# A change to a kernel

A Trainium2 kernel in raw Bass. Each change is traced through the code before it is run; then its result is given, and at the end why.

## The inputs

From the reference program:

~~~python
kernel_name = 'mk_decoder_preln_d1_seqx_r8_756cb6'
~~~

The reference program's inputs, by name, type and shape:

~~~text
x: float32 [4, 256, 256]
ctx_1024: float32 [4, 256, 128]
L0_attn_Wq: float32 [256, 2048]
L0_attn_Wk: float32 [256, 2048]
L0_attn_Wv: float32 [256, 2048]
L0_attn_Wb: float32 [256, 16]
L0_attn_bb: float32 [16]
L0_attn_Wg: float32 [256, 2048]
L0_attn_Wo: float32 [2048, 256]
L0_attn_qconv_w: float32 [2048, 4]
L0_attn_qconv_b: float32 [2048]
L0_attn_kconv_w: float32 [2048, 4]
L0_attn_kconv_b: float32 [2048]
L0_attn_qn_w: float32 [128]
L0_attn_qn_b: float32 [128]
L0_attn_kn_w: float32 [128]
L0_attn_kn_b: float32 [128]
L0_xattn_Wq: float32 [128, 128]
L0_xattn_bq: float32 [128]
L0_xattn_Wk: float32 [128, 128]
L0_xattn_bk: float32 [128]
L0_ffn_gate_weight: float32 [16, 256]
L0_ffn_e_score_correction_bias: float32 [16]
L0_ffn_gate_w: float32 [16, 128, 256]
L0_ffn_up_w: float32 [16, 128, 256]
L0_ffn_down_w: float32 [16, 256, 128]
L0_ffn_sh_gate_w: float32 [256, 256]
L0_ffn_sh_up_w: float32 [256, 256]
L0_ffn_sh_down_w: float32 [256, 256]
~~~

## The kernel

This version passes the check below. Parts that the changes do not touch are left out, as marked.

~~~python
import math
from contextlib import ExitStack
import concourse.bass as bass
from concourse import mybir
F32 = mybir.dt.float32
F32R = mybir.dt.float32r
I32 = mybir.dt.int32
ALU = mybir.AluOpType
ACT = mybir.ActivationFunctionType
AX = mybir.AxisListType
P = 128
B, L, D = 4, 256, 256
T = B * L
TT = T // P
KT = D // P
N = 512
NCH = T // N
BPC = N // L
H = 16
G = 4
NG = H // G
# ... lines 22 to 26 left out
DW = L + P
# ... lines 28 to 45 left out
def c_scores(g, k):
    first = isinstance(g, int) and G * g + k < 2
    return c_project(g, k) + (0 if first else 2)
def c_outputs(g, k):
    return c_scores(g, k) + B
# ... lines 51 to 73 left out
def decoder_layer(nc, x_in, ctx_in, xw_in, xb_in, wb_in, bb_in, w_in, prm_in, wv_in, wo_in,
# ... lines 75 to 78 left out
    with ctx:
        def sb(name, cols, dt=F32, parts=P):
            return ctx.enter_context(nc.sbuf_tensor(name, [parts, cols], dt))
        def sem(name):
            return ctx.enter_context(nc.semaphore(name))
# ... lines 84 to 86 left out
        xT_hi = sb("xT_hi", KT * T, F32R)
        xT_lo = sb("xT_lo", KT * T, F32R)
        attT = sb("attT", KT * T)
# ... lines 90 to 95 left out
        wv_raw = sb("wv_raw", 2 * KT * PW)
        wv_hi = sb("wv_hi", 2 * KT * PW, F32R)
        wv_lo = sb("wv_lo", 2 * KT * PW, F32R)
# ... lines 99 to 115 left out
        stats = sb("stats", 16 * 6)
# ... lines 117 to 119 left out
        small = sb("small", 3 * TT)
        xb = sb("xbias", 2)
        xT = qk
        ctxT = raw[:, 0:T]
        xw = raw[:, T:T + 2 * P]
        qctx, kctx = attT[:, 0:T], attT[:, T:2 * T]
        att = gate[:, 0:2 * T]
        x_norm = values[:, 0:TT * D]
        wb = gate[:, 0:KT * H]
# ... lines 129 to 131 left out
        rw = obet[:, 0:KT * H]
# ... lines 133 to 140 left out
        more, same, before, tile_start = (raw[:, i * RT:(i + 1) * RT] for i in range(4))
        top8 = raw[:, 4 * RT:4 * RT + 8 * TT]
        rw_hi, rw_lo = wv_hi[:, 0:KT * H], wv_lo[:, 0:KT * H]
# ... lines 144 to 149 left out
        act_hi, act_lo = gated_hi[:, 0:T], gated_lo[:, 0:T]
        wb_hi, wb_lo = act_hi[:, 0:KT * H], act_lo[:, 0:KT * H]
        bank = [ctx.enter_context(nc.psum_tensor(f"bank{i}", [P, N], F32)) for i in range(8)]
# ... lines 153 to 158 stand in the diff
        ld_x = [sem(f"ld_x{i}") for i in range(NCH)]
        ld_w = [sem(f"ld_w{i}") for i in range(2)]
        ld_prm = [sem(f"ld_prm{i}") for i in range(G)]
# ... lines 162 to 165 left out
        c_full, c_drained = sem("c_full"), sem("c_drained")
# ... lines 167 to 171 left out
        p_full, p_added = sem("p_full"), sem("p_added")
# ... lines 173 to 176 left out
        ln_rstd, ln_norm_act, ln_norm_dve = sem("ln_rstd"), sem("ln_norm_act"), sem("ln_norm_dve")
        small_split = sem("small_split")
        ln_full, ln_out, ln_split = sem("ln_full"), sem("ln_out"), sem("ln_split")
        x_qk_full, x_qk_ready = sem("x_qk_full"), sem("x_qk_ready")
        x_energy, x_max, x_exp, x_recip = sem("x_energy"), sem("x_max"), sem("x_exp"), sem("x_recip")
        x_soft, x_attT_full, x_attT_ready = sem("x_soft"), sem("x_attT_full"), sem("x_attT_ready")
        x_mix_full, x_mixed = sem("x_mix_full"), sem("x_mixed")
# ... lines 184 to 197 left out
        def _(sp):
# ... lines 199 to 261 left out
            for g in range(NG - 1):
# ... lines 263 to 266 left out
            for k in (2, 3):
                step(NG - 1, k)
# ... lines 269 to 298 left out
        def _(pool):
            def split_low(g, k):
# ... lines 301 to 304 left out
                w = slice(s * 3 * D, (s + 1) * 3 * D)
                nc.gpsimd.tensor_tensor(w_lo[:, w], w_raw[:, w], w_hi[:, w].bitcast(F32),
                                        ALU.subtract).then_inc(w_lo_ready, 1)
            def low_values(pair, s):
                w = slice(s * N, (s + 1) * N)
# ... lines 310 to 312 left out
            def last_tap(g, k, some):
                for u in some:
                    pool.wait_ge(taps_done, units(g, k, 4, u + 1))
                    y = conv_of[k % 2][:, u * N:(u + 1) * N].rearrange("p (b t) -> p b t", b=BPC)[:, :, TAPS - 1:L]
                    r = tap0[:, u * N:(u + 1) * N].rearrange("p (b t) -> p b t", b=BPC)[:, :, 0:L - TAPS + 1]
                    nc.gpsimd.tensor_tensor(y, r, y, ALU.add).then_inc(conv_done, 1)
            def gated_low(g, k, c):
                cc = slice(k % G * T + c * N, k % G * T + (c + 1) * N)
# ... lines 321 to 323 left out
            def low_projection(pair, s):
                w = slice(s * 2 * D, (s + 1) * 2 * D)
# ... lines 326 to 328 left out
            pool.wait_ge(ln_rstd, NCH)
# ... lines 330 to 333 left out
            def low_shared(g, k):
# ... lines 335 to 337 left out
                elif has(g, k + 2):
# ... lines 339 to 359 left out
            for g in range(NG - 1):
# ... lines 361 to 364 left out
            for k in (2, 3):
                step(NG - 1, k)
            def gate_up_low(n, s):
                w = slice(s * 3 * D, s * 3 * D + 2 * D)
# ... lines 369 to 371 left out
            def down_low(n, s):
                w = slice(s * 3 * D + 2 * D, (s + 1) * 3 * D)
# ... lines 374 to 376 left out
            def weigh(n, s, first):
                for c in range(NCH):
                    pool.wait_ge(u_prod, (n - 1) * NCH + c + 1)
                    if not first:
                        pool.wait_ge(e_hi, (n - 2) * NCH + c + 1)
                        pool.wait_ge(e_lo, (n - 2) * NCH + c + 1)
                    cc = slice(c * N, (c + 1) * N)
                    nc.gpsimd.tensor_tensor(act_w[:, cc], prod[:, cc], wbc[:, s * T + c * N:s * T + (c + 1) * N],
                                            ALU.mult).then_inc(e_weighted, 1)
            pool.wait_ge(p_added, TT // 2)
# ... lines 387 to 406 left out
        def _(act):
            def half_norm(i, c):
                act.wait_ge(ln_rstd, NCH * i + c + 1)
                for t in (G * c, G * c + 1):
                    nc.scalar.activation(x_norm[:, t * D:(t + 1) * D], x[:, t * D:(t + 1) * D],
                                         ACT.Identity, scale=rstd[:, t:t + 1],
                                         bias=nmr[:, t:t + 1]).then_inc(ln_norm_act, 1)
            def half_out(i, c, dst):
                for kt in range(KT):
                    act.wait_ge(ln_full, (NCH * i + c) * KT + kt + 1)
                    nc.scalar.activation(dst[:, kt * T + c * N:kt * T + (c + 1) * N],
                                         bank[2 * c + kt][:, :], ACT.Copy).then_inc(ln_out, 1)
            def context_out(u):
                act.wait_ge(x_qk_full, u + 1)
                nc.scalar.activation(attT[:, u * N:(u + 1) * N], bank[4 + u][:, :], ACT.Identity,
# ... lines 422 to 424 left out
            def high(g, k):
                s = k % 2
                w = slice(s * 3 * D, (s + 1) * 3 * D)
# ... lines 428 to 431 left out
            def high_values(g, k):
                s = (k // 2 + 1) % 2
                w = slice(s * N, (s + 1) * N)
# ... lines 435 to 484 left out
            def gated_high(g, k, c):
                cc = slice(k % G * T + c * N, k % G * T + (c + 1) * N)
                act.wait_ge(c_drained, c_outputs(g, k) + (c + 1))
                nc.scalar.activation(gated_hi[:, cc], gated[:, c * N:(c + 1) * N],
                                     ACT.Copy).then_inc(gated_hi_ready, 1)
            def high_projection(pair, s):
                w = slice(s * 2 * D, (s + 1) * 2 * D)
# ... lines 492 to 498 left out
            for c in range(NCH):
                half_norm(0, c)
            context_out(2)
            for c in range(NCH):
                half_out(0, c, xT_hi)
# ... lines 504 to 506 left out
            for c in range(NCH):
                act.wait_ge(b_full, c + 1)
                nc.scalar.activation(betaT[:, c * N:(c + 1) * N], bank[2 + c][0:H, :], ACT.Sigmoid,
# ... lines 510 to 514 left out
            def shared_high(g, k):
                if k % 2:
                    high_projection(g * 2 + k // 2, k // 2)
                elif has(g, k + 2):
                    high_values(g, k)
            def context_exp(some):
# ... lines 521 to 527 stand in the diff
                act.wait_ge(x_recip, half + 1)
# ... lines 529 to 536 stand in the diff
            high(0, 2)
            silu(0, 1, (0,))
            first_taps(0, 1, (2,))
# ... lines 540 to 574 left out
            for g in range(NG - 1):
# ... lines 576 to 579 left out
            step(NG - 1, 2)
            g, k = NG - 1, 3
# ... lines 582 to 585 left out
            context_exp(range(G))
            def gate_up_high(n, s):
                act.wait_ge(ld_w[s], n * 8 + (8 * (H - 1 - s) + 16))
                act.wait_ge(e_full, n * 4 - 8)
                w = slice(s * 3 * D, s * 3 * D + 2 * D)
                nc.scalar.activation(w_hi[:, w], w_raw[:, w], ACT.Copy).then_inc(w_hi_ready, 1)
            def down_high(n, s):
                act.wait_ge(ld_w[s], n * 8 + (8 * (H - 1 - s) + 16))
# ... lines 594 to 601 stand in the diff
                    cc = slice(c * N, (c + 1) * N)
                    nc.scalar.activation(silu_g[:, cc], e_ring[2 * c][:, :], ACT.Silu).then_inc(g_silu, 1)
            def act_high(n, first):
                for c in range(NCH):
                    act.wait_ge(e_weighted, (n - 1) * NCH + c + 1)
                    if not first:
                        act.wait_ge(e_down, n - 1)
                    cc = slice(c * N, (c + 1) * N)
                    nc.scalar.activation(act_hi[:, cc], act_w[:, cc], ACT.Copy).then_inc(e_hi, 1)
# ... lines 611 to 631 stand in the diff
            gate_up_high(4, 1)
            act_high(2, False)
            down_high(3, 0)
# ... lines 635 to 638 left out
            def step(n, s, left=2):
                gate_silu(n, False)
# ... lines 641 to 647 left out
                    step(r * 2 + (3 + s), s)
            step(E_ALL - 1, 0, 1)
            step(E_ALL, 1, 0)
# ... lines 651 to 660 stand in the diff
                a = steps.did(nc.vector.scalar_tensor_tensor(
                    out=s_t[:, c], in0=s_dif[:, c], scalar=width / 4.0, in1=s_dif[:, c],
                    op0=ALU.mult, op1=ALU.mult))
                nc.vector.tensor_tensor(s_sum[:, c], me, mo, ALU.add)
                steps.after(a)
                a = steps.did(nc.vector.scalar_tensor_tensor(
                    out=s_var[:, c], in0=s_var[:, c], scalar=width * EPS, in1=s_t[:, c],
                    op0=ALU.add, op1=ALU.add))
                steps.after(a)
                a = steps.did(nc.vector.tensor_scalar(
                    s_y[:, c].bitcast(I32), s_var[:, c].bitcast(I32), -0.5,
                    RSQRT_SEED + 0.5 * math.log2(width) * 2 ** 23, ALU.mult, ALU.add))
                def square_times(factor):
                    steps.after(a)
                    b = steps.did(nc.vector.tensor_tensor(s_t[:, c], s_y[:, c], s_y[:, c], ALU.mult))
                    steps.after(b)
                    b = steps.did(nc.vector.scalar_tensor_tensor(
                        out=s_t[:, c], in0=s_t[:, c], scalar=factor / width, in1=s_var[:, c],
                        op0=ALU.mult, op1=ALU.mult))
                    steps.after(b)
                third = math.sqrt(3.0 / 8.0)
                square_times(third)
                a = steps.did(nc.vector.scalar_tensor_tensor(
                    out=s_t[:, c], in0=s_t[:, c], scalar=-10.0 / 3.0 * third, in1=s_t[:, c],
                    op0=ALU.add, op1=ALU.mult))
                steps.after(a)
                a = steps.did(nc.vector.scalar_tensor_tensor(
                    out=s_y[:, c], in0=s_t[:, c], scalar=15.0 / 8.0, in1=s_y[:, c],
                    op0=ALU.add, op1=ALU.mult))
                square_times(-0.5)
                a = steps.did(nc.vector.scalar_tensor_tensor(
                    out=rstd[:, c], in0=s_t[:, c], scalar=1.5, in1=s_y[:, c],
                    op0=ALU.add, op1=ALU.mult))
                steps.after(a)
                return nc.vector.scalar_tensor_tensor(
                    out=nmr[:, c], in0=s_sum[:, c], scalar=-0.5, in1=rstd[:, c],
                    op0=ALU.mult, op1=ALU.mult)
            def x_stats(t):
                return nc.vector.bn_stats(stats[:, 6 * t:6 * t + 6], x[:, t * D:(t + 1) * D])
            def half_norm(i, c):
                dve.wait_ge(ln_rstd, NCH * i + c + 1)
                for t in (G * c + 2, G * c + 3):
                    nc.vector.tensor_scalar(x_norm[:, t * D:(t + 1) * D], x[:, t * D:(t + 1) * D],
                                            rstd[:, t:t + 1], nmr[:, t:t + 1], ALU.mult,
                                            ALU.add).then_inc(ln_norm_dve, 1)
            def half_low(i, c):
                for kt in range(KT):
                    cc = slice(kt * T + c * N, kt * T + (c + 1) * N)
                    dve.wait_ge(ln_out, (NCH * i + c) * KT + kt + 1)
                    nc.vector.tensor_tensor(xT_lo[:, cc], bank[2 * c + kt][:, :], xT_hi[:, cc].bitcast(F32),
                                            ALU.subtract).then_inc(ln_split, 1)
            obet_zero = steps.did(nc.vector.memset(obetT, 0.0))
            a = steps.did(nc.vector.memset(dmask[:, :], 0.0))
            for t in range(TT):
                dve.wait_ge(ld_x[t // G], 16)
                ins = x_stats(t)
            steps.after(steps.did(ins))
            norm_factors(TT, D).then_inc(ln_rstd, NCH)
            for c in range(NCH):
                half_norm(0, c)
# ... lines 721 to 723 left out
            for b in range(B):
                nc.vector.tensor_copy(dm[:, b, 0:P], ident[:, :])
                ins = nc.vector.tensor_copy(dm[:, b, L:L + P], ident[:, :])
            ins.then_inc(dmask_ready, 1)
            for c in range(NCH):
                half_low(0, c)
            dve.wait_ge(small_split, 1)
            nc.vector.tensor_tensor(wb_lo, wb, wb_hi.bitcast(F32), ALU.subtract).then_inc(b_lo_ready, 1)
# ... lines 732 to 738 stand in the diff
                t = slice(G * half, G * (half + 1))
                nc.vector.reciprocal(small[:, 2 * TT:3 * TT][:, t], small[:, TT:2 * TT][:, t]).then_inc(x_recip, 1)
            bt_v = beta_tok[:, :].rearrange("p (t h) -> p t h", t=TT)
            def scale_values(at, h, s, units, first=0):
                for i, u in enumerate(units, first):
                    dve.wait_ge(c_full, at + (i + 1))
                    o = s * TT * PW + u * N
                    nc.vector.tensor_tensor(
# ... lines 747 to 749 left out
                        ALU.mult).then_inc(c_drained, 1)
            def head_decay(g, k):
                dve.wait_ge(ld["obet"], units(g, k, 16, 16))
                if not (isinstance(g, int) and G * g + k < 1):
                    dve.wait_ge(c_drained, c_scores(g, k - 1) + B)
                nc.vector.tensor_tensor_scan(decay[:, :], obet[:, :],
                                             dmask[:, :], 0.0, ALU.mult, ALU.add).then_inc(decay_ready, 1)
            def head_stats(g, k, some):
                for u in some:
                    dve.wait_ge(t_full, units(g, k, 8, u + 1))
                    for i in range(G):
                        t = u * G + i
                        ins = nc.vector.bn_stats(stats[:, 6 * t:6 * t + 6], t_ring[u][:, i * P:(i + 1) * P])
                    if u == 2 * NCH - 1:
                        ins.then_inc(stats_ready, 1)
            def head_factors(g, k):
# ... lines 766 to 768 left out
                norm_factors(2 * TT, P).then_inc(rstd_ready, 1)
            def taps(g, k, u):
# ... lines 771 to 773 left out
                for back in (1, 2):
                    y = conv_of[k % 2][:, u * N:(u + 1) * N].rearrange("p (b t) -> p b t", b=BPC)[:, :, back:L]
                    r = a_ring[u % 2][:, :].rearrange("p (b t) -> p b t", b=BPC)[:, :, 0:L - back]
                    ins = nc.vector.scalar_tensor_tensor(
                        out=y, in0=r, scalar=prm[:, o + 3 - back:o + 4 - back], in1=y,
                        op0=ALU.mult, op1=ALU.add)
# ... lines 780 to 783 left out
            def decayed(g, k, some):
                dve.wait_ge(decay_ready, units(g, k, 1, 1))
                for b in some:
                    dve.wait_ge(c_full, c_scores(g, k) + (b + 1))
                    bb_ = slice(b * DW, (b + 1) * DW)
                    nc.vector.tensor_tensor(probs[:, bb_], c_ring[b % 2][:, 0:DW], decay[:, bb_],
                                            ALU.mult).then_inc(c_drained, 1)
            def gated_out(g, k, c):
                dve.wait_ge(gate_drained, units(g, k, NCH, NCH))
                dve.wait_ge(c_full, c_outputs(g, k) + (c + 1))
                if not (isinstance(g, int) and G * g + k < 1):
                    dve.wait_ge(gated_lo_ready, units(g, k, NCH, c - 1))
                nc.vector.tensor_tensor(gated[:, c * N:(c + 1) * N], c_ring[c % 2][:, :],
                                        gate[:, k * T + c * N:k * T + (c + 1) * N],
                                        ALU.mult).then_inc(c_drained, 1)
            def add_projection(at, i, u):
                dve.wait_ge(c_full, at + (i + 1))
                xs = x[:, u * N:(u + 1) * N]
                nc.vector.tensor_tensor(xs, c_ring[u % 2][:, :], xs, ALU.add).then_inc(c_drained, 1)
# ... lines 803 to 808 left out
            nc.vector.tensor_scalar(ob[:, :, 1:L], bt[:, :, 1:L], -1.0, 1.0, ALU.mult,
                                    ALU.add).then_inc(obet_ready, 1)
            nc.vector.tensor_scalar(ob[:, :, L + 1:DW], bt[:, :, P + 1:L], -1.0, 1.0, ALU.mult,
                                    ALU.add).then_inc(obet_ready, 1)
# ... lines 813 to 815 left out
            nc.vector.tensor_copy(beta_tok[:, :], bank[2][:, 0:TT * H]).then_inc(b_tok_ready, 1)
# ... lines 817 to 825 left out
            def step(g, k):
                head_factors(g, k)
                if has(g, k - 1):
                    gated_out(*head(g, k - 1), 1)
# ... lines 830 to 855 left out
                gated_out(g, k, 0)
            step(0, 0)
            step(0, 1)
            for g in range(NG - 1):
# ... lines 860 to 863 left out
            step(NG - 1, 2)
            g, k = NG - 1, 3
            head_factors(g, k)
            gated_out(g, k - 1, 1)
            context_max(0)
            context_max(1)
            head_decay(g, k)
# ... lines 871 to 904 stand in the diff
                    dve.wait_ge(g_silu, (n - 1) * NCH + c + 1)
                    if not first:
                        dve.wait_ge(e_weighted, (n - 2) * NCH + c + 1)
                    cc = slice(c * N, (c + 1) * N)
                    nc.vector.tensor_tensor(prod[:, cc], e_ring[2 * c + 1][:, :], silu_g[:, cc],
                                            ALU.mult).then_inc(u_prod, 1)
            def act_low(n):
                for c in range(NCH):
                    dve.wait_ge(e_hi, (n - 1) * NCH + c + 1)
                    cc = slice(c * N, (c + 1) * N)
                    nc.vector.tensor_tensor(act_lo[:, cc], act_w[:, cc], act_hi[:, cc].bitcast(F32),
                                            ALU.subtract).then_inc(e_lo, 1)
            def by_tile(ap):
                return ap.rearrange("p (t e) -> p t e", t=TT)
            def spread(ap, n):
                return ap.unsqueeze(2).broadcast_to([P, TT, n])
            def op(*instructions):
# ... lines 922 to 927 stand in the diff
            op(nc.vector.tensor_tensor(by_tile(choice), by_tile(score),
                                       rb.unsqueeze(1).broadcast_to([P, TT, E_ROUTED]), ALU.add))
            c4 = choice.rearrange("p (q e) -> p e q", e=EPG)
# ... lines 931 to 935 left out
            op(nc.vector.tensor_tensor(top, hi1, hi2, ALU.max),
               nc.vector.tensor_tensor(sec, hi1, hi2, ALU.min),
# ... lines 938 to 944 stand in the diff
            m4, s4 = (a.rearrange("p (t e f) -> p t e f", t=TT, e=EG) for a in (more, same))
            lower = tie.rearrange("p (e f) -> p e f", e=EG).unsqueeze(1).broadcast_to([P, TT, EG, EG])
# ... lines 947 to 949 left out
            op(nc.vector.tensor_tensor(m4, m4, s4, ALU.add))
            op(nc.vector.tensor_reduce(by_tile(gmask), m4, op=ALU.add, axis=AX.X))
            op(nc.vector.tensor_scalar(gmask, gmask, TOPK_GROUP - 0.5, None, ALU.is_lt))
            u_times(1, True, (1,))
# ... lines 954 to 956 left out
            op(nc.vector.tensor_scalar(gmask, gmask, -VERY_NEGATIVE, VERY_NEGATIVE, ALU.mult, ALU.add))
            op(nc.vector.tensor_tensor(k4, k4, gm4, ALU.add))
            act_low(1)
            u_times(2, chunks=(0,))
# ... lines 961 to 968 left out
            op(nc.vector.tensor_reduce(above, by_tile(more), op=ALU.add, axis=AX.X),
               nc.vector.tensor_tensor_scan(before, tile_start, same, 0.0, ALU.mult, ALU.add))
            u_times(2, chunks=(1,))
            op(nc.vector.tensor_tensor(by_tile(before), by_tile(before), spread(above, E_ROUTED), ALU.add))
# ... lines 973 to 978 stand in the diff
            op(nc.vector.tensor_scalar(dn, dn, 1e-20, None, ALU.add))
            op(nc.vector.reciprocal(dn, dn))
# ... lines 981 to 987 stand in the diff
                    act_low(r * 2 + (3 + s))
            for u in range(TT // 2):
                dve.wait_ge(y_full, u + 1)
                xs = x[:, u * N:(u + 1) * N]
                nc.vector.tensor_tensor(xs, y_acc[u][:, :], xs, ALU.add).then_inc(y_added, 1)
        @block.tensor
        def _(pe):
            def mm(o, l, r, start, stop):
                return nc.tensor.matmul(o, l, r, start=start, stop=stop)
# ... lines 997 to 1000 left out
            def half_transpose(i, c):
                pe.wait_ge(ln_norm_act, 2 * (NCH * i + c + 1))
                pe.wait_ge(ln_norm_dve, 2 * (NCH * i + c + 1))
                for kt in range(KT):
                    for j in range(G):
                        t = c * G + j
                        ins = nc.tensor.transpose(bank[2 * c + kt][:, j * P:(j + 1) * P],
                                                  x_norm[:, t * D + kt * P:t * D + (kt + 1) * P], ident[:, :])
                    ins.then_inc(ln_full, 1)
            def context_qk(u):
                pe.wait_ge(ld["ctx"], 48)
                s, c = divmod(u, NCH)
                mm(bank[4 + u][:, :], xw[:, s * P:(s + 1) * P], ctxT[:, c * N:(c + 1) * N],
# ... lines 1014 to 1018 left out
            for c in range(NCH):
                half_transpose(0, c)
            context_qk(3)
# ... lines 1022 to 1039 stand in the diff
                        t = c * G + j
                        ins = nc.tensor.transpose(bank[i % 2][:, j * P:(j + 1) * P],
                                                  att[:, t * L + nt * P:t * L + (nt + 1) * P], ident[:, :])
                    ins.then_inc(x_attT_full, 1)
            def beta_logits():
                pe.wait_ge(b_lo_ready, 1)
                for c in range(NCH):
                    for kt in range(KT):
                        w = slice(kt * H, (kt + 1) * H)
                        ins = mm3(bank[2 + c][0:H, :], wb_hi[:, w], wb_lo[:, w],
                                  xs_(xT_hi, kt, c * N, (c + 1) * N), xs_(xT_lo, kt, c * N, (c + 1) * N),
                                  kt == 0, kt == KT - 1)
                    ins.then_inc(b_full, 1)
            def beta_tokens():
                pe.wait_ge(b_ready, NCH)
                for t in range(TT):
                    ins = nc.tensor.transpose(bank[2][:, t * H:(t + 1) * H], betaT[:, t * P:(t + 1) * P],
# ... lines 1057 to 1060 left out
            def values_of(at, s, units, split, first=0):
                pe.wait_ge(wv_lo_ready, split)
                for i, u in enumerate(units, first):
                    if not (isinstance(at, int) and at + i < 2):
                        pe.wait_ge(c_drained, at + (i - 1))
                    for j in range(2):
                        t = 2 * u + j
                        for kt in range(KT):
                            w = slice(s * N + kt * PW, s * N + (kt + 1) * PW)
                            ins = mm3(c_ring[i % 2][:, j * PW:(j + 1) * PW], xs_(xT_hi, kt, t * P, (t + 1) * P),
                                      xs_(xT_lo, kt, t * P, (t + 1) * P), wv_hi[:, w], wv_lo[:, w],
                                      kt == 0, kt == KT - 1)
                    ins.then_inc(c_full, 1)
            def project_in(g, k, what, chunks=range(NCH)):
# ... lines 1075 to 1077 left out
                for c in chunks:
# ... lines 1079 to 1081 left out
                    elif not (isinstance(g, int) and G * g + k < 1):
                        pe.wait_ge(gate_drained, units(g, k - 1, NCH, u + 1))
                    for kt in range(KT):
                        o = s * 3 * D + what * D + kt * P
                        ins = mm3(a_ring[c % 2][:, :], w_hi[:, o:o + P], w_lo[:, o:o + P],
                                  xs_(xT_hi, kt, c * N, (c + 1) * N), xs_(xT_lo, kt, c * N, (c + 1) * N),
                                  kt == 0, kt == KT - 1)
# ... lines 1089 to 1108 left out
            def scores(g, k, some):
                for b in some:
                    pe.wait_ge(t_drained, units(g, k, 8, 7 + b // BPC))
                    pe.wait_ge(c_drained, c_scores(g, k) + (b - 1))
                    q0, k0 = b * L, T + b * L
                    mm(c_ring[b % 2][:, 0:L], qk[:, k0:k0 + P], qk[:, q0:q0 + L], True, True)
                    mm(c_ring[b % 2][:, L:DW], qk[:, k0 + P:k0 + L], qk[:, q0 + P:q0 + L],
                       True, True).then_inc(c_full, 1)
            def outputs(g, k, some):
                for c in some:
                    pe.wait_ge(c_drained, c_outputs(g, k) + (c - 1))
                    for i in range(BPC):
                        b = c * BPC + i
                        v = (k // 2) * TT * PW + 2 * b * PW + (k % 2) * P
                        v0, v1 = values[:, v:v + P], values[:, v + PW:v + PW + P]
                        o = c_ring[c % 2]
                        mm(o[:, i * L:(i + 1) * L], v0, probs[:, b * DW:b * DW + L], True, False)
                        ins = mm(o[:, i * L + P:(i + 1) * L], v1, probs[:, b * DW + L:(b + 1) * DW], False, True)
                    ins.then_inc(c_full, 1)
            def project_out(g, k, some):
# ... lines 1129 to 1131 left out
                for i in some:
                    pe.wait_ge(c_drained, c_project(g, k) + (i - 1))
                    for j in range(2):
                        t = 4 * (k % 2) + 2 * i + j
                        for h in range(2):
                            hh = 2 * s + h
                            gt, w = slice(hh * T + t * P, hh * T + (t + 1) * P), slice(hh * D, (hh + 1) * D)
                            ins = mm3(c_ring[i][:, j * D:(j + 1) * D], gated_hi[:, gt], gated_lo[:, gt],
                                      wo_hi[:, w], wo_lo[:, w], h == 0, h == 1)
# ... lines 1141 to 1147 stand in the diff
                for j in range(2):
                    t = 2 * u + j
                    o = p_acc[u][:, j * D:(j + 1) * D]
                    gt, w = slice(hh * T + t * P, hh * T + (t + 1) * P), slice(hh * D, (hh + 1) * D)
                    if h == 0:
                        mm3(o, gated_hi[:, gt], gated_lo[:, gt], wo_hi[:, w], wo_lo[:, w], j == 0, False,
                            loose=True)
                    else:
                        ins = nc.tensor.matmul(o, gated[:, t * P:(t + 1) * P], wo_raw[:, D:2 * D],
                                               start=False, stop=True, skip_group_check=True)
                        if j:
                            ins.then_inc(p_full, 1)
            pe.wait_ge(ln_split, KT)
            project_in(0, 0, 0, (0,))
            pe.wait_ge(ln_split, KT * NCH)
# ... lines 1163 to 1176 left out
            def step(g, k):
# ... lines 1178 to 1208 left out
                outputs(g, k, (0,))
# ... lines 1210 to 1212 left out
                outputs(g, k, (1,))
            step(0, 0)
            step(0, 1)
            for g in range(NG - 1):
# ... lines 1217 to 1220 left out
            step(NG - 1, 2)
            g, k = NG - 1, 3
            energies(0)
            project_out(g, k, (0,))
            energies(1)
            to_features(g, k, (0, 1))
            project_out(g, k, (1,))
            to_features(g, k, (2, 3))
# ... lines 1229 to 1249 stand in the diff
                        for nt in range(KT):
                            ins = mm(bank[4 + u][:, i * D:(i + 1) * D],
                                     xT[:, nt * T + t * P:nt * T + (t + 1) * P],
# ... lines 1253 to 1258 stand in the diff
                    w = slice(kt * H, (kt + 1) * H)
                    ins = mm3(bank[4 + c][0:E_ROUTED, :], rw_hi[:, w], rw_lo[:, w],
                              xs_(xT_hi, kt, c * N, (c + 1) * N), xs_(xT_lo, kt, c * N, (c + 1) * N),
                              kt == 0, kt == KT - 1)
                ins.then_inc(r_full, 1)
            def gate_up(n, s, first=False, chunks=range(NCH)):
                pe.wait_ge(w_lo_ready, n + H)
                for c in chunks:
                    for j in range(2):
                        if not first:
                            pe.wait_ge(g_silu if j == 0 else u_prod, (n - 2) * NCH + c + 1)
                        for kt in range(KT):
                            o = s * 3 * D + j * D + kt * P
                            ins = mm3(e_ring[2 * c + j][:, :], w_hi[:, o:o + P], w_lo[:, o:o + P],
                                      xs_(xT_hi, kt, c * N, (c + 1) * N), xs_(xT_lo, kt, c * N, (c + 1) * N),
                                      kt == 0, kt == KT - 1)
                        ins.then_inc(e_full, 1)
            def down(n, s, first, last):
                if not (isinstance(n, int) and n <= E_SHARED):
                    pe.wait_ge(down_lo_ready, n - E_SHARED)
                o = s * 3 * D + 2 * D
                for t in range(TT):
                    if t % G == 0:
                        pe.wait_ge(e_lo, (n - 1) * NCH + t // G + 1)
                    tt = slice(t * P, (t + 1) * P)
                    ins = mm3(y_acc[t // 2][:, (t % 2) * D:(t % 2 + 1) * D], act_hi[:, tt], act_lo[:, tt],
                              w_hi[:, o:o + D], w_lo[:, o:o + D], first and t % 2 == 0, last, loose=True)
                    if last and t % 2:
# ... lines 1287 to 1308 stand in the diff
            for c in range(NCH):
                for j in range(G):
                    t = c * G + j
                    ins = nc.tensor.transpose(e_ring[2 + c][0:E_ROUTED, j * P:(j + 1) * P],
                                              weight[:, t * E_ROUTED:(t + 1) * E_ROUTED], ident[:, :])
# ... lines 1314 to 1320 stand in the diff
                for s in range(2):
                    gate_up(r * 2 + (5 + s), s)
                    down(r * 2 + (4 + s), 1 - s, False, False)
            down(E_ALL, 1, False, True)
def kernel(**inputs):
# ... lines 1326 to 1329 left out
    def tiles(w):
        return w.reshape(KT, P, -1).transpose(1, 0, 2)
    def tokens(v):
        return v.reshape(TT, P, D).transpose(1, 0, 2).reshape(P, TT * D)
    heads = [tiles(a[f"L0_attn_{n}"]).reshape(P, KT, H, P).transpose(2, 0, 1, 3) for n in ("Wq", "Wk", "Wg")]
# ... lines 1335 to 1342 left out
    wv = tiles(a["L0_attn_Wv"]).reshape(P, KT, NP, PW).transpose(2, 0, 1, 3).reshape(NP, P, KT * PW)
    wo = a["L0_attn_Wo"].reshape(NP, 2, P, D).transpose(0, 2, 1, 3).reshape(NP, P, 2 * D)
    def up(w):
        return w.reshape(-1, P, KT, P).transpose(0, 3, 2, 1).reshape(-1, P, D)
# ... lines 1347 to 1352 left out
    arrays = {
# ... lines 1354 to 1357 left out
        "wb": tiles(a["L0_attn_Wb"]).reshape(P, KT * H),
        "bb": a["L0_attn_bb"].reshape(H, 1),
        "w": np.concatenate([wh, we]), "prm": prm, "wv": wv, "wo": wo,
        "rw": tiles(a["L0_ffn_gate_weight"].T).reshape(P, KT * E_ROUTED),
# ... lines 1362 to 1373 left out
    return got.reshape(P, TT, D).transpose(1, 0, 2).reshape(B, L, D)
~~~

## The check

Each version is built for the chip and then run in the instruction-level simulator with its race detector on. The run must end, and the outputs must be finite and agree with the reference within bounds. A version can fail by a data race, a semaphore race, a deadlock, NaN or inf, wrong values, a read of memory that it has not written, or a refusal by the build. The simulator fills memory that was never written with NaN and refuses most reads of bytes that still belong to an earlier tile.

## Change 1, to the kernel above

~~~diff
--- before.py
+++ after.py
@@ -153,6 +153,7 @@
         a_ring, t_ring, c_ring = bank[0:2], bank[2:6], bank[6:8]
         e_ring, y_acc = bank[0:4], bank[4:8]
         p_acc = bank[2:6]
+        energy = (bank[0], bank[1], bank[0], bank[6])
         att_units = (0, NCH, 1, NCH + 1)
         ld = {n: sem("ld_" + n) for n in
               ("const", "tie", "ctx", "beta", "router", "obet", "wo", "obet_rows", "route_rows", "out")}
@@ -521,7 +522,7 @@
                 for t in some:
                     act.wait_ge(x_max, 2 * (t // 2) + 2)
                     nc.scalar.activation(att[:, t * L:(t + 1) * L],
-                                         bank[t // 2 % 2][:, (t % 2) * L:(t % 2 + 1) * L], ACT.Exp,
+                                         energy[t // 2][:, (t % 2) * L:(t % 2 + 1) * L], ACT.Exp,
                                          bias=small[:, t:t + 1],
                                          accum_out=small[:, TT + t:TT + t + 1]).then_inc(x_exp, 1)
             def context_soft(half):
@@ -529,8 +530,8 @@
                 for t in range(half * G, (half + 1) * G):
                     nc.scalar.activation(att[:, t * L:(t + 1) * L], att[:, t * L:(t + 1) * L], ACT.Copy,
                                          scale=small[:, 2 * TT + t:2 * TT + t + 1]).then_inc(x_soft, 1)
-            def context_att():
-                for i, u in enumerate(att_units):
+            def context_att(half):
+                for i, u in enumerate(att_units[2 * half:2 * half + 2], 2 * half):
                     act.wait_ge(x_attT_full, i + 1)
                     nc.scalar.activation(attT[:, u * N:(u + 1) * N], bank[i % 2][:, :],
                                          ACT.Copy).then_inc(x_attT_ready, 1)
@@ -594,8 +595,8 @@
                 act.wait_ge(e_down, n - 2)
                 w = slice(s * 3 * D + 2 * D, (s + 1) * 3 * D)
                 nc.scalar.activation(w_hi[:, w], w_raw[:, w], ACT.Copy).then_inc(down_hi_ready, 1)
-            def gate_silu(n, first):
-                for c in range(NCH):
+            def gate_silu(n, first, chunks=range(NCH)):
+                for c in chunks:
                     act.wait_ge(e_full, (n - 1) * 4 + 2 * c + 1)
                     if not first:
                         act.wait_ge(u_prod, (n - 2) * NCH + c + 1)
@@ -611,21 +612,26 @@
             act.wait_ge(ld["router"], 32)
             nc.scalar.activation(rw_hi, rw, ACT.Copy).then_inc(small_split, 1)
             context_soft(0)
-            context_exp(range(G, TT))
+            context_exp((4, 5))
+            context_att(0)
+            half_norm(1, 0)
+            context_exp((6, 7))
+            half_out(1, 0, xT)
             context_soft(1)
-            context_att()
-            for i, dst in ((1, xT), (2, xT_hi)):
-                for c in range(NCH):
-                    half_norm(i, c)
-                for c in range(NCH):
-                    half_out(i, c, dst)
+            context_att(1)
+            half_norm(1, 1)
+            half_out(1, 1, xT)
+            for c in range(NCH):
+                half_norm(2, c)
+                half_out(2, c, xT_hi)
             for c in range(NCH):
                 act.wait_ge(r_full, c + 1)
                 nc.scalar.activation(scoreT[:, c * N:(c + 1) * N], bank[4 + c][0:E_ROUTED, :],
                                      ACT.Sigmoid).then_inc(r_score, 1)
+            gate_silu(1, True, (0,))
             act.wait_ge(r_tok_full, 1)
             nc.scalar.activation(score, bank[4][:, 0:TT * E_ROUTED], ACT.Copy).then_inc(r_tok_ready, 1)
-            gate_silu(1, True)
+            gate_silu(1, True, (1,))
             gate_up_high(3, 0)
             act_high(1, True)
             gate_silu(2, False)
@@ -651,10 +657,10 @@
         @block.vector
         def _(dve):
             steps = Steps(dve, dve_step, body=G * 15)
-            def norm_factors(tiles, width):
-                st = stats[:, 0:6 * tiles].rearrange("p (t s) -> p s t", s=6)
+            def norm_factors(tiles, width, first=0):
+                st = stats[:, 6 * first:6 * (first + tiles)].rearrange("p (t s) -> p s t", s=6)
                 me, m2e, mo, m2o = st[:, 1, :], st[:, 2, :], st[:, 4, :], st[:, 5, :]
-                c = slice(0, tiles)
+                c = slice(first, first + tiles)
                 dif = steps.did(nc.vector.tensor_tensor(s_dif[:, c], me, mo, ALU.subtract))
                 nc.vector.tensor_tensor(s_var[:, c], m2e, m2o, ALU.add)
                 steps.after(dif)
@@ -732,7 +738,7 @@
             def context_max(e):
                 dve.wait_ge(x_energy, e + 1)
                 for t in (2 * e, 2 * e + 1):
-                    nc.vector.tensor_reduce(small[:, t:t + 1], bank[e % 2][:, (t % 2) * L:(t % 2 + 1) * L],
+                    nc.vector.tensor_reduce(small[:, t:t + 1], energy[e][:, (t % 2) * L:(t % 2 + 1) * L],
                                             op=ALU.max, axis=AX.X, negate=True).then_inc(x_max, 1)
             def context_recip(half):
                 dve.wait_ge(x_exp, G * (half + 1))
@@ -871,34 +877,36 @@
             add_unit(g, k, 0)
             add_unit(g, k, 1)
             decayed(g, k, range(B))
-            context_max(2)
-            gated_out(g, k, 0)
-            context_recip(0)
-            context_max(3)
-            gated_out(g, k, 1)
-            context_recip(1)
-            def add_and_norm(i, full, banks, drained):
-                def add(u):
+            def add_half(c, full, banks, drained):
+                for u in (2 * c, 2 * c + 1):
                     dve.wait_ge(full, u + 1)
                     xs = x[:, u * N:(u + 1) * N]
                     nc.vector.tensor_tensor(xs, banks[u][:, :], xs, ALU.add).then_inc(drained, 1)
-                add(0)
-                for u in range(TT // 2):
-                    if u + 1 < TT // 2:
-                        add(u + 1)
-                    dve.wait_ge(drained, u + 1)
-                    for t in (2 * u, 2 * u + 1):
-                        ins = x_stats(t)
+                for t in range(G * c, G * (c + 1)):
+                    dve.wait_ge(drained, t // 2 + 1)
+                    ins = x_stats(t)
                 steps.after(steps.did(ins))
-                norm_factors(TT, D).then_inc(ln_rstd, NCH)
-                for c in range(NCH):
-                    half_norm(i, c)
-            add_and_norm(1, p_full, p_acc, p_added)
+            def norm_half(i, c):
+                norm_factors(G, D, G * c).then_inc(ln_rstd, 1)
+                half_norm(i, c)
+            gated_out(g, k, 0)
+            context_max(2)
+            context_recip(0)
+            add_half(0, p_full, p_acc, p_added)
+            gated_out(g, k, 1)
+            norm_half(1, 0)
+            context_max(3)
+            add_half(1, p_full, p_acc, p_added)
+            context_recip(1)
+            norm_half(1, 1)
             dve.wait_ge(small_split, 2)
             nc.vector.tensor_tensor(rw_lo, rw, rw_hi.bitcast(F32), ALU.subtract).then_inc(r_lo_ready, 1)
-            add_and_norm(2, x_mix_full, bank[4:8], x_mixed)
-            for c in range(NCH):
-                half_low(2, c)
+            add_half(0, x_mix_full, bank[4:8], x_mixed)
+            norm_half(2, 0)
+            add_half(1, x_mix_full, bank[4:8], x_mixed)
+            half_low(2, 0)
+            norm_half(2, 1)
+            half_low(2, 1)
             def u_times(n, first=False, chunks=range(NCH)):
                 for c in chunks:
                     dve.wait_ge(e_full, (n - 1) * 4 + 2 * c + 2)
@@ -922,6 +930,7 @@
                 steps.after(steps.did(instructions[-1]))
             op(nc.vector.memset(tile_start, 1.0))
             nc.vector.memset(by_tile(tile_start)[:, :, 0:1], 0.0)
+            u_times(1, True, (0,))
             dve.wait_ge(r_tok_ready, 1)
             dve.wait_ge(ld["router"], 32)
             dve.wait_ge(ld["tie"], 16)
@@ -938,7 +947,6 @@
                nc.vector.tensor_tensor(lo1, lo1, lo2, ALU.max))
             op(nc.vector.tensor_tensor(sec, sec, lo1, ALU.max))
             op(nc.vector.tensor_tensor(top, top, sec, ALU.add))
-            u_times(1, True, (0,))
             v = by_tile(top)
             other = v.unsqueeze(2).broadcast_to([P, TT, EG, EG])
             own = v.unsqueeze(3).broadcast_to([P, TT, EG, EG])
@@ -973,6 +981,7 @@
             op(nc.vector.tensor_scalar(before, before, TOP_K + 0.5, None, ALU.is_lt))
             op(nc.vector.tensor_tensor(same, same, before, ALU.mult))
             op(nc.vector.tensor_tensor(same, same, more, ALU.add))
+            act_low(2)
             op(nc.vector.tensor_tensor(weight, same, score, ALU.mult))
             dn = denom[:, 0:TT]
             op(nc.vector.tensor_reduce(dn, by_tile(weight), op=ALU.add, axis=AX.X))
@@ -981,7 +990,6 @@
             op(nc.vector.tensor_scalar(dn, dn, ROUTED_SCALE, None, ALU.mult))
             nc.vector.tensor_tensor(by_tile(weight), by_tile(weight), spread(dn, E_ROUTED),
                                     ALU.mult).then_inc(r_ready, 1)
-            act_low(2)
             with dve.Fori(0, E_ROUTED // 2) as r:
                 for s in range(2):
                     u_times(r * 2 + (3 + s))
@@ -1022,18 +1030,21 @@
             def energies(b):
                 if b < 2:
                     pe.wait_ge(gate_drained, NCH * (H - 1) + b + 1)
+                elif b == 2:
+                    pe.wait_ge(x_exp, 2)
                 else:
-                    pe.wait_ge(x_exp, 2 * (b - 1))
+                    pe.wait_ge(c_drained, c_outputs(NG - 1, G - 1) + 1)
                 for t in (2 * b, 2 * b + 1):
-                    ins = mm(bank[b % 2][:, (t % 2) * L:(t % 2 + 1) * L], qctx[:, t * P:(t + 1) * P],
+                    ins = mm(energy[b][:, (t % 2) * L:(t % 2 + 1) * L], qctx[:, t * P:(t + 1) * P],
                              kctx[:, b * L:(b + 1) * L], True, True)
                 ins.then_inc(x_energy, 1)
-            def context_weights():
-                for i, u in enumerate(att_units):
-                    nt, c = divmod(u, NCH)
-                    pe.wait_ge(x_soft, G * (c + 1))
+            def context_weights(c):
+                pe.wait_ge(x_soft, G * (c + 1))
+                for i in (2 * c, 2 * c + 1):
+                    u = att_units[i]
+                    nt = u // NCH
                     if i < 2:
-                        pe.wait_ge(x_exp, TT - 2 * (1 - i))
+                        pe.wait_ge(x_exp, (6, 4)[i])
                     else:
                         pe.wait_ge(x_attT_ready, i - 1)
                     for j in range(G):
@@ -1141,7 +1152,9 @@
                     ins.then_inc(c_full, 1)
             def project_last(h, u):
                 hh = 2 * ((NP - 1) % 2) + h
-                if h == 0:
+                if h == 1:
+                    pe.wait_ge(c_drained, c_outputs(NG - 1, G - 1) + (u // 2 + 1))
+                else:
                     pe.wait_ge(wo_lo_ready, NP)
                     pe.wait_ge(gated_lo_ready, NCH * (H - 2) + u // 2 + 1)
                     pe.wait_ge(t_drained, 8 * (H - 1) + 4 + u + 1)
@@ -1229,21 +1242,20 @@
             project_last(0, 0)
             project_last(0, 1)
             scores(g, k, range(B))
+            outputs(g, k, (0,))
             energies(2)
-            outputs(g, k, (0,))
-            energies(3)
+            project_last(1, 0)
+            project_last(1, 1)
+            outputs(g, k, (1,))
             project_last(0, 2)
             project_last(0, 3)
-            outputs(g, k, (1,))
-            for u in range(TT // 2):
-                pe.wait_ge(c_drained, c_outputs(NG - 1, G - 1) + (u // 2 + 1))
-                project_last(1, u)
-            context_weights()
-            pe.wait_ge(x_attT_ready, KT * NCH)
-            for c in range(NCH):
-                half_transpose(1, c)
-            for c in range(NCH):
+            energies(3)
+            context_weights(0)
+            project_last(1, 2)
+            project_last(1, 3)
+            def mix(c):
                 pe.wait_ge(ln_out, (NCH + c + 1) * KT)
+                pe.wait_ge(x_attT_ready, KT * (c + 1))
                 for u in (2 * c, 2 * c + 1):
                     for i in range(2):
                         t = 2 * u + i
@@ -1253,6 +1265,11 @@
                                      attT[:, nt * T + (t // KT) * L:nt * T + (t // KT + 1) * L],
                                      nt == 0, nt == KT - 1)
                     ins.then_inc(x_mix_full, 1)
+            half_transpose(1, 0)
+            mix(0)
+            context_weights(1)
+            half_transpose(1, 1)
+            mix(1)
             def router_logits(c):
                 pe.wait_ge(r_lo_ready, 1)
                 for kt in range(KT):
@@ -1287,22 +1304,24 @@
                         ins.then_inc(y_full, 1)
                 if not last:
                     ins.then_inc(e_down, 1)
-            for c in range(NCH):
-                half_transpose(2, c)
-            for c in range(NCH):
-                pe.wait_ge(ln_split, KT * NCH + (c + 1) * KT)
-                router_logits(c)
+            half_transpose(2, 0)
+            pe.wait_ge(ln_split, KT * NCH + KT)
+            router_logits(0)
             gate_up(1, 0, True, (0,))
+            half_transpose(2, 1)
+            pe.wait_ge(ln_split, 2 * KT * NCH)
+            router_logits(1)
+            gate_up(1, 0, True, (1,))
             pe.wait_ge(r_score, NCH)
             for t in range(TT):
                 ins = nc.tensor.transpose(bank[4][:, t * E_ROUTED:(t + 1) * E_ROUTED],
                                           scoreT[:, t * P:(t + 1) * P], ident[0:E_ROUTED, 0:E_ROUTED])
             ins.then_inc(r_tok_full, 1)
-            gate_up(1, 0, True, (1,))
             gate_up(2, 1)
             pe.wait_ge(r_tok_ready, 1)
             down(1, 0, True, False)
             gate_up(3, 0, chunks=(0,))
+            down(2, 1, False, False)
             pe.wait_ge(r_ready, 1)
             pe.wait_ge(g_silu, 2 * NCH)
             pe.wait_ge(u_prod, 2 * NCH)
@@ -1314,7 +1333,6 @@
                 ins.then_inc(r_tr_full, 1)
             pe.wait_ge(r_tr_ready, NCH)
             gate_up(3, 0, chunks=(1,))
-            down(2, 1, False, False)
             gate_up(4, 1)
             down(3, 0, False, False)
             with pe.Fori(0, E_ROUTED // 2 - 1) as r:
~~~

### Trace

1. Hunks in order.
- Names: `energy = (bank[0], bank[1], bank[0], bank[6])`. Energies of batch 3 leave bank 1 for bank 6.
- ACT `context_exp` reads `energy[t // 2]`.
- ACT `context_att(half)` drains two of the four attT units, from banks 0 and 1.
- ACT `gate_silu` takes chunks.
- ACT tail: the exps, att drains, half_norm and half_out of passes 1 and 2 are interleaved by half. Semaphores x_exp, x_soft, x_attT_ready, ln_norm_act, ln_out.
- DVE `norm_factors` gets `first`: columns of stats, s_*, rstd, nmr.
- DVE `context_max` reads `energy[e]`.
- DVE tail: `add_and_norm` becomes `add_half` and `norm_half`. ln_rstd rises by 1 per half.
- DVE: `u_times(1, True, (0,))` and `act_low(2)` move earlier.
- PE `energies`, `context_weights(c)`: new waits.
- PE `project_last`: the c_drained wait moves inside for h == 1.
- PE tail: outputs, energies, project_last reordered; `mix(c)` split by half, banks 4 to 7.
- PE: half_transpose(2, c), router logits and gate_up interleaved; `down(2, 1)` earlier.

2. Energies. `energies(2)` writes bank 0 after `pe.wait_ge(x_exp, 2)`, so exps 0 and 1 have read it. Exp follows `x_max`, so the max reads are done as well. `energies(3)` writes bank 6, which is c_ring[0]. Its last user is outputs(0), read by `gated_out(g, k, 0)`, and the wait is `c_outputs(NG - 1, G - 1) + 1`. That closes bank 6 on the input side.

3. Do the early waits deadlock? DVE runs gated_out 0, context_max(2), context_recip(0), add_half(0), gated_out 1, norm_half(1, 0), context_max(3), add_half(1), context_recip(1), norm_half(1, 1). PE runs outputs(0), energies(2), project_last(1, 0..1), outputs(1), project_last(0, 2..3), energies(3), context_weights(0), project_last(1, 2..3). context_max(2) needs energies(2), which needs only exps 0 and 1. add_half(0) needs p_full 2, from project_last(1, 0..1), which wait on gated_out 0. gated_out 1 needs outputs(1), next on PE. context_max(3) needs energies(3), which needs gated_out 0. context_weights(0) needs x_soft 4 and x_exp 6. ACT's context_soft(0) needs x_recip 1, and exps 4 and 5 need x_max 6. add_half(1) needs p_full 4, which PE reaches without DVE's norm_half(1, 1). No cycle appears here.

4. context_weights(0): i = 0 writes bank 0 and waits x_exp 6, so exps 4 and 5 of energy[2] are finished. i = 1 writes bank 1 and waits x_exp 4, covering exps 2 and 3. attT units 0 and 2 hold batches 0 and 1 for both nt, which is what mix(0) reads. Bank 0 and 1 reuse by half_transpose(1, 0): ACT issues context_att(0) before half_norm(1, 0), and PE waits ln_norm_act 6. The Trainium skill gives ScalarE a strict FIFO, so the drains precede that count.

5. x_norm is values. DVE writes it in half_norm(1, 0) after gated_out 1, whose c_full wait covers outputs(1), the last reader of values. ACT's part waits ln_rstd 3, which rises after that. ln_rstd: 2 from pass 0, then 3, 4, 5, 6, matching `NCH * i + c + 1`.

6. Which accumulator banks does mix(c) overwrite? `p_acc = bank[2:6]`, so p_acc[0..3] are banks 2, 3, 4, 5. mix writes `bank[4 + u]` with `nt == 0` as start: mix(0) takes u = 0, 1, banks 4 and 5; mix(1) banks 6 and 7. Banks 4 and 5 are p_acc[2] and p_acc[3], drained by `add_half(1, p_full, p_acc, p_added)` through `nc.vector.tensor_tensor(xs, banks[u][:, :], xs, ALU.add)` for u = 2, 3. What makes mix(0) follow those reads?

7. Waits of mix(0): `pe.wait_ge(ln_out, (NCH + c + 1) * KT)` is ln_out ≥ 6, and `x_attT_ready` ≥ 2. Earlier on PE: half_transpose(1, 0) waits ln_norm_act 6 and ln_norm_dve 6. No p_added wait stands in any of these printed bodies.
- ln_norm_dve 6 comes from half_norm(1, 0) inside norm_half(1, 0), which DVE issues before add_half(1).
- ln_norm_act 6 comes from ACT's half_norm(1, 0), gated by ln_rstd 3, from the same norm_half(1, 0).
- ln_out 6 comes from half_out(1, 0, xT), two activations waiting ln_full 5 and 6 (half_transpose(1, 0)). On ACT it stands behind `context_exp((6, 7))`, which waits x_max 8. x_max 8 is raised by context_max(3), again before add_half(1).
- x_attT_ready 2 is context_att(0), earlier still.
So the latest DVE event that reaches mix(0) is the end of context_max(3). The next DVE work is add_half(1), whose reads of banks 4 and 5 lie after it.

8. Could another chain close it? In the old order, ln_out 6 followed `norm_factors(TT, D)`, which followed all four adds; that tie is gone with the split. Pool waits `pool.wait_ge(p_added, TT // 2)`, but mix(0) waits on nothing raised by Pool. ACT's context_soft(1), which needs x_recip 2 from after add_half(1), stands after half_out(1, 0). PE's own context_weights(1), which waits x_soft 8 and would bring that chain in, stands after mix(0). project_last(1, 2..3) precede mix(0) on PE; they let the reads begin and do not wait for their end. The pair stays unordered.

9. Effect: after context_max(3), ACT does two exps and two 512-column copies while DVE does two 512-column adds. Timing may favour the adds, yet DVE waits first on p_full 3 and 4, and nothing forces the result. The Trainium skill says a TensorE write and a VectorE read of one bank and quadrant must be guarded by a semaphore. Both use all 128 partitions of banks 4 and 5.

10. Other reuse, briefly. half_transpose(1, 1) writes banks 2 and 3, drained by add_half(0) ahead of norm_half(1, 0). context_weights(1) writes banks 0 and 1 after mix(0) waited ln_out 6, so half_out(1, 0) has read them. mix(1) on bank 6 waits ln_out 8, behind exps 6 and 7; bank 7 was read by gated_out 1 before norm_half(1, 0). router_logits(0) on bank 4 follows add_half(0, x_mix_full) through pass 2's norm.

11. The expert start. gate_up(1, 0, chunk 0) writes banks 0 and 1 after ln_split 6, behind half_out(2, 0) and half_low(2, 0). half_transpose(2, 1) uses banks 2 and 3, read by half_out(1, 1) before mix(1) ran. The score transposes in bank 4 wait r_score 2. down(2, 1) waits e_lo 3 and 4 from act_low(2), now before r_ready; act_low(2) needs e_hi 4, from act_high(2), which needs e_down 1 from down(1). down(1) precedes it on PE, so no cycle shows.

12. Weighing: the single fault found is mix(0) overwriting p_acc[2] and p_acc[3] with no order against add_half(1)'s reads. It exists in the synchronisation graph whatever the durations, so a race detector should name it on bank 4 or 5 before any output is compared. Wrong values are a lesser possibility on a slow DVE. The forecast is a data race.

Verdict before the run: it fails with a data race (chance of passing: 6 in 100).

### Result

The version failed with a data race.

~~~text
PsumBankConflict: PSUM bank conflict (core 0): PE WRITE(bank4) and the earlier DVE READ(bank4) both use PSUM bank 4, partitions 0-31, and nothing orders them: the earlier instruction is DVE instruction #856 and engine PE is only synchronized with DVE instructions through #855.
Prior Instruction I-3995 : DVE TensorTensor wait:S[p_full]>=3 out=[dt.float32@x_set+1024:[[2048, 128], [1, 512]]] in=[dt.float32@bank4_set:[[512, 128], [1, 512]], dt.float32@x_set+1024:[[2048, 128], [1, 512]]] op=AluOpType.add  update:S[p_added]++1
Current Instruction I-7122 :  PE Matmult wait:S[x_attT_ready]>=2 out=[dt.float32@bank4_set:[[512, 128], [1, 256]]] in=[dt.float32@attT_set:[[2048, 128], [1, 256]], dt.float32@qk_set:[[2048, 128], [1, 128]]] start_tensor_calc=True stop_tensor_calc=False tile_size=(128, 128) tile_position=(0, 0) 
~~~

## Trying a fix

Steps 6 to 8 found this fault. The message's Matmult, waiting on `x_attT_ready` 2, is `mix(0)`; DVE #856, waiting on `p_full` 3, is `add_half(1)` draining `p_acc[2]`, bank 4. Splitting `add_and_norm` removed the order. `mix` needs a `p_added` wait, which covers bank 5 too.

~~~diff
--- before.py
+++ after.py
@@ -1257,4 +1257,5 @@
                 pe.wait_ge(ln_out, (NCH + c + 1) * KT)
                 pe.wait_ge(x_attT_ready, KT * (c + 1))
+                pe.wait_ge(p_added, TT // 2)
                 for u in (2 * c, 2 * c + 1):
                     for i in range(2):
~~~

Four DVE adds raise `p_added` to 4, so the wait puts both reads of banks 4 and 5 before `mix(0)`. No cycle appears: `add_half(1)` needs `context_max(3)` and `p_full` 4, whose PE producers stand before `mix(0)`. Nothing raises the count past 4, so the new wait brings no semaphore race. The other bank reuses recount cleanly; the remaining risk is a hidden fault in the reordered tail or in left-out lines. Chance of passing: 87 in 100.

The patched version passed the check.

The pass confirms that `pe.wait_ge(p_added, TT // 2)` orders the reads of banks 4 and 5 before `mix(0)`; it does not show how the patched version behaves on a chip, where it was not run. The patch cures the fault and keeps the split by half. It gives up the overlap of `mix(0)` with `add_half(1)`. In `mix(1)` the wait adds nothing: `ln_out` 8 already follows both adds.

## Why change 1 failed

The deciding rule is that a TensorE write and a VectorE read of one bank and quadrant must be ordered; the checker's message applies it and the Trainium skill's PSUM page states it. Before the change, `norm_factors(TT, D)` followed all four adds, so `ln_rstd`, and through it `ln_out`, came after them. A run on a chip could go wrong too: a collision error, or the projection sum overwritten before it is added (not run).

The trace in hindsight. The forecast was right. Steps 6 to 8 decided it, and their counts hold when recounted: `ln_out` 6, `x_attT_ready` 2, `ln_full` 5 and 6, `x_max` 8.

Step 8 puts Pool's `p_added` wait aside by the printed PE waits; Pool's body there is left out, and the message agrees. Step 9 left the timing open; the message objects that nothing orders the two accesses, and does not say whether they overlapped. With the wait added, the patched version passes, which also agrees with the no-deadlock findings of steps 3 and 11.

To carry over. When a step whose end ordered a later stage is split, list every PSUM bank that the later stage overwrites and find, for each, a wait, its own or through a chain of other waits and program order, that puts the bank's last read by another engine before the write.
